# A change to a kernel

A Trainium2 kernel in raw Bass. Each change is traced through the code before it is run; then its result is given, and at the end why.

## The inputs

From the reference program:

~~~python
kernel_name = 'mk_gnn_preln_d4_gnn_r16_a962d7'
~~~

The reference program's inputs, by name, type and shape:

~~~text
x: float32 [6250, 128]
src: int32 [100000]
dst: int32 [100000]
edge_attr_3: float32 [100000, 3]
L0_gnn_W1: float32 [128, 128]
L0_gnn_b1: float32 [128]
L0_gnn_W2: float32 [128, 128]
L0_gnn_b2: float32 [128]
L2_gnn_W: float32 [128, 128]
L2_gnn_b: float32 [128]
L3_gnn_W1: float32 [131, 128]
L3_gnn_b1: float32 [128]
L3_gnn_W2: float32 [128, 128]
L3_gnn_b2: float32 [128]
L3_gnn_gamma: float32 [128]
L3_gnn_beta: float32 [128]
~~~

## The kernel

This version passes the check below. Parts that the changes do not touch are left out, as marked.

~~~python
import math
import concourse.bass as bass
from concourse import mybir
from contextlib import ExitStack
P = 128
N_NODES = 6250
N_EDGES = 100000
D_EDGE = 3
TILES = 4
CHUNK = TILES * P
CHUNKS = math.ceil(N_EDGES / CHUNK)
DST_ROW = CHUNK // 2
DST_ROWS = CHUNKS * CHUNK // DST_ROW
BLOCKS = math.ceil(N_NODES / P)
GROUP = 4
NB = math.ceil(BLOCKS / GROUP) * GROUP
GROUPS = NB // GROUP
STEPS = CHUNKS + BLOCKS - 1
# ... lines 19 to 21 left out
PIECE = NB // PIECES
NORM_GROUPS = 6
UNROLL = 4
WINDOWS = STEPS // UNROLL
LONG = 12
HOTS = 4
LOADED = 8
CAPS = 8
CAP_DIM = P // CAPS
# ... lines 31 to 36 left out
CONV1, CONV2, CAPS1, CAPS2, CAPS3, MEAN, EDGE = range(7)
# ... lines 38 to 42 left out
def build(nc, x_in, src_in, dst_in, dst_rows_in, row_last_in, last_row_in, last_col_in, attr_rows, w1, b1, w2, b2, w_mean, b_mean,
# ... lines 44 to 50 left out
    with ctx:
        def sb(name, shape, dt=fp32):
            return ctx.enter_context(nc.sbuf_tensor(name, shape, dt))
        def psum(name, shape, dt=fp32):
            return ctx.enter_context(nc.psum_tensor(name, shape, dt))
# ... lines 56 to 59 left out
        acc = sb("acc", [P, NB, P])
        u_parts = sb("u_parts", [P, NB, 3, P], bf16)
        deg = sb("deg", [P, NB])
        dinv = sb("dinv", [P, NB])
        rdeg = sb("rdeg", [P, NB])
# ... lines 65 to 67 left out
        caps_sq = sb("caps_sq", [P, NB * CAPS])
        wide = sb("wide", [P, 2, GROUP, P])
# ... lines 70 to 82 left out
        prob_n = sb("prob_n", [P, HOTS, TILES * CAPS])
# ... lines 84 to 89 left out
        iota = sb("iota", [P, 256])
# ... lines 91 to 97 left out
        before = sb("before", [P, 2, 256])
# ... lines 99 to 101 left out
        node_id = sb("node_id", [P, NB])
        found = sb("found", [P, NB])
        found_i = sb("found_i", [P, NB], i32)
        below = sb("below", [P, NB])
        first_edge = sb("first_edge", [P, NB + 1])
        next_row = sb("next_row", [P, P])
        next_block = sb("next_block", [P, P])
        ident = sb("ident", [P, P])
        ident16 = sb("ident16", [P, P], bf16)
        ones = sb("ones", [P, P])
# ... lines 112 to 118 left out
        B2 = sb("B2", [P, P])
        BM = sb("BM", [P, P])
        BE = sb("BE", [P, P])
        BO = sb("BO", [P, P])
        GA = sb("GA", [P, P])
        BT = sb("BT", [P, P])
        ps_sum = [psum(f"ps_sum{i}", [P, 512]) for i in range(2)]
        ps_c = [psum(f"ps_c{i}", [P, TILES * P]) for i in range(2)]
        ps_t = [bank[:, :].bitcast(bf16)[:, 0:TILES * P] for bank in ps_c]
        ps_u = [psum(f"ps_u{i}", [P, TILES * P]) for i in range(2)]
        ps_a = psum("ps_a", [P, TILES * P])
# ... lines 130 to 137 stand in the diff
                                          .rearrange("p (t f) -> p t f", f=P) for i in range(4))
        tables = {p: nc.dram_tensor(f"table{p}", [NB * P, P], fp32, kind="Internal").ap() for p in GATHERS}
        hot_rows = nc.dram_tensor("hot_rows", [STEPS, P, 2 * TILES * P], bf16, kind="Internal").ap()
        z_rows = nc.dram_tensor("z_rows", [CHUNKS, P, TILES * P], fp32, kind="Internal").ap()
# ... lines 142 to 164 left out
        hot_ready = sem("hot_ready")
        hot16_ready = sem("hot16_ready")
        hots_saved = [sem(f"hots_saved{k}") for k in range(HOTS)]
# ... lines 168 to 182 left out
        msg_ready = sem("msg_ready")
# ... lines 184 to 190 left out
        win_out = sem("win_out")
# ... lines 192 to 205 left out
        win_rows_ready = sem("win_rows_ready")
# ... lines 207 to 229 left out
        ENGINE = mybir.EngineType
# ... lines 231 to 239 left out
        def ring_at(chunk, p=CAPS1):
# ... lines 241 to 272 left out
        def over_steps(eng, engine, body, lag, unroll=UNROLL, fixed=1, reach=None):
            reach = lag if reach is None else reach
            window = UNROLL * max(1, math.ceil(reach / UNROLL))
            def rounds(s0, k0, n, back):
                chunks = chunks_of(engine, s0 - back if back else s0, back + n)
                for k, s in enumerate(steps_from(eng, s0, n)):
                    body(s, k0 + k, lambda d, k=k: chunks[back + k - d], lambda d, s=s: not s.fixed or s + 0 >= d)
            heads = next(n for n in range(max(fixed, window // UNROLL, math.ceil(lag / UNROLL)), STEPS) if (STEPS - n * UNROLL) % unroll == 0)
            for head in range(heads):
                rounds(head * UNROLL, head * UNROLL, UNROLL, min(head * UNROLL, window))
            with eng.Fori(0, (STEPS - heads * UNROLL) // unroll) as g:
                rounds(g * unroll + heads * UNROLL, heads * UNROLL, unroll, window)
            if lag:
                chunks = chunks_of(engine, STEPS - window, window)
                for k, s in enumerate(steps_from(eng, STEPS, lag)):
                    body(s, STEPS + k, lambda d, k=k: chunks[window + k - d], lambda d, k=k: d > k)
        def on(k, age):
            return (k - age) % UNROLL == 0
        def blocks_at(eng, s, age, chunk):
            at = s.back(age)
            first = block_of(at, chunk(age))
            return ds(first if at.fixed else eng.snap(first), GROUP)
        def starts(s, age):
            return s.fixed and s + 0 == age
        assert GROUPS % 2 == 1 and UNROLL % HOTS == 0
        def message(eng, buf, chunk, shares):
# ... lines 299 to 305 stand in the diff
        assert LOADED == len(hot_pairs) == 2 * UNROLL and STEPS % LOADED == UNROLL
        def hots_there(s, n):
            at = s + 0 if s.fixed else UNROLL + s.k
            used = (n - 1) * (STEPS // LOADED + (at % LOADED < STEPS % LOADED))
            count = 16 * (at // LOADED + 1 + used)
            return count if s.fixed else s.at((LOADED, count - 16 * UNROLL // LOADED))
# ... lines 312 to 320 left out
        def near(b):
            half, at = divmod(b, NB // 2)
            place = acc[:, :, :].rearrange("p b f -> p (b f)") if half == 0 else \
# ... lines 324 to 335 left out
        def _(sp):
# ... lines 337 to 357 left out
            for p in PASSES:
                loads = p in (CAPS2, CAPS3)
                if p in (CONV1, MEAN):
                    source = acc if p == CONV1 else h
                    for i, (g0, g1) in enumerate(CUTS):
# ... lines 363 to 369 left out
                        sp.dma_start(tables[p].rearrange("(b p) f -> p b f", p=P)[:, b0:b1, :],
                                     source[:, b0:b1, :]).then_inc(table_stored, 16)
# ... lines 372 to 446 left out
        def _(pool):
# ... lines 448 to 455 left out
            nc.gpsimd.memset(ones[:, :], 1.0).then_inc(consts_ready, 1)
            nc.gpsimd.memset(next_row[:, :], 0.0).then_inc(ident_ready, 1)
            nc.gpsimd.memset(next_block[:, :], 0.0).then_inc(ident_ready, 1)
            nc.gpsimd.memset(ident[:, :], 0.0).then_inc(ident_ready, 1)
            nc.gpsimd.memset(ident16[:, :], 0.0).then_inc(ident_ready, 1)
            pool.wait_ge(ident_ready, 4)
            for m, base in ((ident, 0), (ident16, 0), (next_row, -1), (next_block, P - 1)):
# ... lines 463 to 473 left out
            def messages(m):
                G = STEPS * (CAPS1 + m)
                def body(s, k, chunk, have):
                    if k % 2 == 0:
                        at = k % HOTS
                        pool.wait_ge(exp_inverted, s + (G + 2))
                        pool.wait_ge(msg_ready, s + (G - 2))
                        nc.gpsimd.tensor_tensor(
                            prob_n[:, at:at + 2, :].rearrange("p i (t c) -> p (i t) c", c=CAPS),
                            prob[:, at:at + 2, :].rearrange("p i (t c) -> p (i t) c", c=CAPS),
                            psums[:, at:at + 2, :].rearrange("p i t -> p (i t)").unsqueeze(2)
# ... lines 485 to 491 stand in the diff
                slots = SLOTS[p]
                if before_this:
                    pool.wait_ge(slot_free, before_this)
                if p in (CONV1, MEAN):
# ... lines 496 to 510 left out
        def _(pe):
            pe.wait_ge(before_ready, 1)
            for g in range(2):
                last = nc.tensor.matmul(ps_a[:, 0:256], lhsT=ones[:, :], rhs=before[:, g, :],
                                        start=(g == 0), stop=(g == 1))
            last.then_inc(chunks_summed, 1)
            pe.wait_ge(ident_ready, 8)
            for i, (b0, b1) in enumerate(DEG_PARTS):
                pe.wait_ge(first_ready, i + 1)
                nc.tensor.matmul(ps_b[:, b0:b1], lhsT=next_row[:, :], rhs=first_edge[:, b0:b1],
                                 start=True, stop=False)
                nc.tensor.matmul(ps_b[:, b0:b1], lhsT=next_block[:, :], rhs=first_edge[:, b0 + 1:b1 + 1],
                                 start=False, stop=True).then_inc(next_first, 1)
            pe.wait_ge(w_loaded, N_W)
            def turn(s, m, age):
# ... lines 526 to 529 left out
                for t in range(GROUP):
                    last = nc.tensor.transpose(ps_a[:, t * P:(t + 1) * P], win_in[:, t, :], ident[:, :])
                last.then_inc(win_turned, UNROLL)
            def multiply(s, m, age, weights):
                at = s.back(age)
                pe.wait_ge(win_copied, at + (STEPS * m + UNROLL))
                if m or not starts(s, age):
                    pe.wait_ge(win_out, at + STEPS * m)
                for t in range(GROUP):
                    last = nc.tensor.matmul(ps_b[:, t * P:(t + 1) * P], lhsT=win_t[:, t, :],
                                            rhs=weights[:, :], start=True, stop=True)
                last.then_inc(win_mm, UNROLL)
            def turn_rows(s, age):
                at = s.back(age)
                pe.wait_ge(win_normed, at + (STEPS + UNROLL))
                if not starts(s, age):
                    pe.wait_ge(row_copied, at + 0)
                for t in range(GROUP):
                    last = nc.tensor.transpose(ps_c[0][:, t * P:(t + 1) * P], win_h[:, t, :], ident[:, :])
                last.then_inc(row_turned, UNROLL)
            def multiply_rows(s, age):
                at = s.back(age)
                pe.wait_ge(row_copied, at + UNROLL)
                if not starts(s, age):
                    pe.wait_ge(win_rows_ready, at + STEPS)
                for t in range(GROUP):
                    last = nc.tensor.matmul(ps_c[1][:, t * P:(t + 1) * P], lhsT=row_t[:, t, :],
                                            rhs=WE[:, :], start=True, stop=True)
                last.then_inc(row_mm, UNROLL)
            def sum_step(s, k, p, rows, sums=ps_sum):
                pe.wait_ge(hot_ready, s + (1 + STEPS * p))
                if not (s.fixed and s + STEPS * p < len(sums)):
                    pe.wait_ge(step_added, s + (STEPS * p + 1 - len(sums)))
                for t in range(TILES):
                    last = nc.tensor.matmul(sums[k % len(sums)][:, 0:P], lhsT=onehot[:, k % HOTS, t, :],
                                            rhs=rows(t), start=(t == 0), stop=(t == TILES - 1))
                last.then_inc(step_summed, 1)
            def plain_pass(p, m, weights):
                def body(s, k, chunk, have):
                    if have(0):
                        pe.wait_ge(landed, in_range(chunk(0)) + (1 + CHUNKS * p))
                        rows = ring_of(p)[:, ds(ring_at(chunk(0), p), TILES * P)]
                        sum_step(s, k, p, lambda t: rows[:, t * P:(t + 1) * P], plain_sums)
                    if on(k, 7) and have(7):
                        turn(s, m, 7)
                    if on(k, 8) and have(8):
                        multiply(s, m, 8, weights)
                    if p == MEAN and on(k, 13) and have(13):
                        turn_rows(s, 13)
                    if p == MEAN and on(k, 14) and have(14):
                        multiply_rows(s, 14)
                over_steps(pe, ENGINE.PE, body, 14 if p == MEAN else 8, reach=0)
            def caps_pass(n, p):
                G = STEPS * p
                lag = SUM_LAG[p]
                def body(s, k, chunk, have):
                    if have(0):
                        if p == CAPS1:
                            pe.wait_ge(hot16_ready, s + (G + 1))
                            for t in range(TILES):
                                last = nc.tensor.transpose(ps_t[k % 2][:, t * P:(t + 1) * P],
                                                           hots[:, k % HOTS, 0, t * P:(t + 1) * P],
                                                           ident16[:, :])
                            last.then_inc(turned, 1)
# ... lines 594 to 599 left out
                        for t in range(TILES):
                            for i in range(3):
                                last = nc.tensor.matmul(
                                    ps_u[k % 2][:, t * P:(t + 1) * P],
                                    lhsT=hot_pairs[k % (HOTS if p == CAPS1 else LOADED)][:, 1, t * P:(t + 1) * P],
                                    rhs=parts[:, i * P:(i + 1) * P], start=(i == 0), stop=(i == 2))
                        last.then_inc(u_ready, 1)
                    if have(lag):
                        pe.wait_ge(msg_ready, s + (G + 1 - lag))
# ... lines 609 to 611 left out
            def edge_pass():
                G = STEPS * EDGE
                def body(s, k, chunk, have):
# ... lines 615 to 620 left out
                    if have(2):
                        pe.wait_ge(msg_ready, s + (G - 1))
# ... lines 623 to 637 left out
            plain_pass(MEAN, 2, WM)
            edge_pass()
        @block.scalar
        def _(act):
            roots = [0]
            def root(buf):
                roots[0] += 1
                act.wait_ge(root_in, roots[0])
                nc.scalar.activation(buf, buf, ACT.Sqrt).then_inc(root_out, 1)
            def copy_turned(s, m, age):
# ... lines 648 to 651 left out
                nc.scalar.activation(win_t.rearrange("p t f -> p (t f)"), ps_a[:, :], ACT.Copy)\
                  .then_inc(win_copied, UNROLL)
            def copy_rows(s, age):
                at = s.back(age)
                act.wait_ge(row_turned, at + UNROLL)
                if not starts(s, age):
                    act.wait_ge(row_mm, at + 0)
                nc.scalar.activation(row_t.rearrange("p t f -> p (t f)"), ps_c[0][:, :], ACT.Copy)\
                  .then_inc(row_copied, UNROLL)
            def root_window(s, n, age):
                at = s.back(age)
# ... lines 663 to 673 stand in the diff
            def store_window(s, place, rows, ready, count):
                act.wait_ge(ready, count)
                act.dma_start(place, rows).then_inc(rows_stored, 16)
            def plain_pass(p, m):
                def rows_of(q, win):
                    return tables[q].rearrange("(b p) f -> p b f", p=P)[:, win, :]
                def body(s, k, chunk, have):
                    if on(k, 7) and have(7):
                        copy_turned(s, m, 7)
                    if p == CONV1 and on(k, 12) and have(12):
                        win = blocks_at(act, s, 12, chunk)
                        store_window(s, rows_of(CONV2, win), h[:, win, :], win_out, s.back(12) + UNROLL)
                    if p != CONV1 and on(k, 11) and have(11):
                        root_window(s, m - 1, 11)
                    if p != CONV1 and on(k, 12) and have(12):
                        win = blocks_at(act, s, 12, chunk)
                        if p == MEAN:
# ... lines 691 to 694 left out
                        norm_window(s, m - 1, 12, (acc if p == CONV2 else h)[:, win, :], win, ACT.Relu)
                        if p == CONV2:
                            act.wait_ge(win_normed, s.back(12) + UNROLL)
                            nc.scalar.activation(win_sq.rearrange("p t f -> p (t f)"),
                                                 win_h.rearrange("p t f -> p (t f)"), ACT.Square)\
# ... lines 700 to 706 stand in the diff
                    if p == CONV2 and on(k, 14) and have(14):
                        win = blocks_at(act, s, 14, chunk)
                        store_window(s, rows_of(CAPS1, win), win_h, win_rows_ready, s.back(14) + UNROLL)
                    if p == MEAN and on(k, 15) and have(15):
                        win = blocks_at(act, s, 15, chunk)
                        store_window(s, rows_of(EDGE, win), win_rows, win_rows_ready,
                                     s.back(15) + (STEPS + UNROLL))
                over_steps(act, ENGINE.Activation, body, {CONV1: 12, CONV2: 14, MEAN: 15}[p])
            norms = [0]
            def norm_rows(source, to, func=ACT.Relu, groups=NORM_GROUPS):
# ... lines 717 to 721 left out
                norm_groups(source, to, func, 0, groups)
            def norm_groups(source, to, func, g0, g1):
                with act.Fori(g0, g1) as g:
                    norm_group(source, to, func, g)
            def norm_group(source, to, func, g):
                for t in range(GROUP):
                    last = nc.scalar.activation(group_block(to, g, t), group_block(source, g, t), func,
                                                bias=group_block(shift_cols, g, t),
                                                scale=group_block(rstd_cols, g, t))
                last.then_inc(blocks_normed, 1)
            rstd_cols, shift_cols = (small[:, i, :].unsqueeze(2) for i in (3, 4))
            def norm_caps(n, buf, parts=True):
# ... lines 734 to 736 left out
                def roots_of(q):
                    act.wait_ge(caps_summed, PIECES * (n - 1) + q + 1)
                    cols = caps_sq[:, q * PIECE * CAPS:(q + 1) * PIECE * CAPS]
                    nc.scalar.activation(cols, cols, ACT.Sqrt).then_inc(caps_rooted, 1)
# ... lines 741 to 772 left out
            for n, p in enumerate((CAPS1, CAPS2, CAPS3)):
                G = STEPS * p
# ... lines 775 to 778 left out
                def save(s, k):
                    act.wait_ge(hot_t_ready, s + (G + 1))
                    act.dma_start(hot_rows[ds(s + 0, 1), :, :].rearrange("s p n -> (s p) n"),
                                  hots[:, k % HOTS, :, :].rearrange("p i n -> p (i n)"))\
                       .then_inc(hots_saved[k % HOTS], 16)
                def body(s, k, have, first=False, n=n, p=p, G=G):
                    if have(0) and p == CAPS1:
                        if not first:
                            act.wait_ge(hots_saved[k % HOTS], s.in_rounds(16, 0))
                        act.wait_ge(hot_ready, s + (G + 1))
                        nc.scalar.activation(hots[:, k % HOTS, 0, :],
                                             onehot[:, k % HOTS, :, :].rearrange("p t f -> p (t f)"),
                                             ACT.Copy).then_inc(hot16_ready, 1)
# ... lines 792 to 803 left out
                    if p != CAPS1 and have(1):
                        act.wait_ge(hots_loaded[(k - 1) % LOADED], hots_there(s.back(1), n))
                        act.wait_ge(step_summed, s + (G - HOTS))
# ... lines 807 to 812 left out
                if p != CAPS1:
                    if p == CAPS2:
                        for k in range(HOTS):
                            act.wait_ge(hots_saved[k], 16 * (STEPS // HOTS))
# ... lines 817 to 828 left out
                body(steps_from(act, STEPS, 1)[0], UNROLL, lambda d: d > 0)
                norm_caps(n + 1, x, p != CAPS3)
            norm_rows(x, h)
            plain_pass(MEAN, 2)
            norm_groups(h, x, ACT.Relu, 0, GROUPS)
            act.sem_inc(attr_t_ready, STEPS * EDGE)
            act.sem_inc(msg_ready, STEPS)
            G = STEPS * EDGE
            def body(s, k, chunk, have):
                if have(0):
# ... lines 839 to 841 left out
                    nc.scalar.activation(attr_t[0:TILES * D_EDGE, k % 2, :],
                                         attr[:, ds((chunk(0) % FAR) * P, P)], ACT.Copy)\
                      .then_inc(attr_t_ready, 1)
                if have(1):
# ... lines 846 to 848 left out
                    nc.scalar.activation(msg[:, (k - 1) % 2, :], zu[:, (k - 1) % 2, :], ACT.Gelu)\
                      .then_inc(msg_ready, 1)
                if on(k, 8) and have(8):
                    copy_turned(s, 3, 8)
# ... lines 853 to 859 stand in the diff
                                 win_rows_ready, s.back(16) + (2 * STEPS + UNROLL))
            over_steps(act, ENGINE.Activation, body, 16)
        @block.vector
        def _(dve):
            links = [0]
            V = nc.vector
            def link(ins):
                links[0] += 1
                ins.then_inc(chain, 1)
                dve.wait_ge(chain, links[0])
            def each_group(body, first=0):
                with dve.Fori(first, GROUPS) as g:
                    for t in range(GROUP):
                        last = body(g, t)
                    last.then_inc(chain, 1)
# ... lines 875 to 880 left out
            def per_row(rows, shape):
                return rows.unsqueeze(2).to_broadcast(shape)
            def per_feature(tile, n):
                return tile[:, :].unsqueeze(1).to_broadcast([P, n, P])
# ... lines 885 to 887 left out
            def layernorm(source, to):
# ... lines 889 to 896 left out
                V.tensor_scalar(var, diff, 1.0 / P, LN_EPS, ALU.mult, ALU.add).then_inc(root_in, 1)
                root()
                link(V.reciprocal(rstd, var))
                V.scalar_tensor_tensor(out=shift, in0=total, scalar=-0.5, in1=rstd, op0=ALU.mult,
                                       op1=ALU.mult).then_inc(moments_ready, 1)
                norms[0] += 1
                if source is None:
                    return
                dve.wait_ge(moments_ready, norms[0])
                each_group(lambda g, t: V.tensor_scalar(
                    group_block(to, g, t), group_block(source, g, t),
                    group_block(small[:, 3, :].unsqueeze(2), g, t),
                    group_block(small[:, 4, :].unsqueeze(2), g, t), ALU.mult, ALU.add), NORM_GROUPS)
                own = to[:, NORM_GROUPS * GROUP:, :]
                link(V.tensor_scalar(own, own, 0.0, None, ALU.max))
                dve.wait_ge(blocks_normed, NORMED[norms[0]])
            def read_window(s, m, p, age, into):
# ... lines 914 to 917 left out
                into(win_in).then_inc(win_read, UNROLL)
                dve.wait_ge(win_read, at + (STEPS * m + UNROLL))
            def product_of(s, m, age):
# ... lines 921 to 930 stand in the diff
                dve.wait_ge(win_out, at + (STEPS * m + UNROLL))
                V.memset(small[:, 7, 0:1], 0.0)
                for t in range(GROUP):
                    last = V.bn_stats(stats[:, t, :], rows[:, t, :])
                last.then_inc(win_counted, UNROLL)
# ... lines 936 to 939 left out
                V.tensor_tensor(total, mean_e, mean_o, ALU.add)
                V.tensor_tensor(var, var_e, var_o, ALU.add).then_inc(win_spread, UNROLL)
                dve.wait_ge(win_spread, done)
                V.tensor_tensor(square, diff, diff, ALU.mult).then_inc(win_squared, UNROLL)
                dve.wait_ge(win_squared, done)
                V.scalar_tensor_tensor(out=diff, in0=square, scalar=P / 4.0, in1=var, op0=ALU.mult,
                                       op1=ALU.add).then_inc(win_mixed, UNROLL)
                dve.wait_ge(win_mixed, done)
                V.tensor_scalar(var, diff, 1.0 / P, LN_EPS, ALU.mult, ALU.add).then_inc(win_var, UNROLL)
            def window_scales(s, n, age, cols):
                done = s.back(age) + (STEPS * n + UNROLL)
                dve.wait_ge(win_root, done)
                V.reciprocal(small[:, 3, cols], small[:, 2, 0:GROUP]).then_inc(win_inverted, UNROLL)
                dve.wait_ge(win_inverted, done)
                V.scalar_tensor_tensor(out=small[:, 4, cols], in0=small[:, 0, 0:GROUP], scalar=-0.5,
                                       in1=small[:, 3, cols], op0=ALU.mult, op1=ALU.mult)\
                 .then_inc(win_moments, UNROLL)
            def mark(done):
                V.tensor_scalar(small[:, 7, 0:1], small[:, 6, 0:1], 1.0, None, ALU.mult)\
                 .then_inc(done, 1)
            def rows(buf, win):
                return per_row(buf[:, win], [P, GROUP, P])
            def hot(s, k, chunk, p):
                row0 = s + 0
                if not (s.fixed and s + STEPS * p < HOTS):
                    dve.wait_ge(step_summed, s + (STEPS * p + 1 - HOTS))
# ... lines 966 to 972 stand in the diff
                if not s.fixed:
                    place = dve.snap(place)
                at = ds(place, P)
                dve.wait_ge(step_summed, s + (STEPS * p + 1))
                if not (s.fixed and s + STEPS * p == 0):
                    dve.wait_ge(step_added, s + STEPS * p)
                to = sums_in[p][:, at]
                V.tensor_tensor(to, sums[k % len(sums)][:, 0:P], to, ALU.add)\
                 .then_inc(step_added, 1)
            def plain_pass(p, window, lag):
                ahead = len(plain_sums) - 1
                def body(s, k, chunk, have):
# ... lines 985 to 989 left out
                over_steps(dve, ENGINE.DVE, body, lag)
# ... lines 991 to 993 left out
            V.memset(first_edge[:, NB:NB + 1], 0.0)
            link(V.tensor_copy(row_last, row_last_i))
            for q in range(GROUPS):
                for b in range(q * GROUP, (q + 1) * GROUP):
                    at = b % PIECE * DST_ROWS
                    last = V.tensor_scalar(less_rows[:, at:at + DST_ROWS], row_last, node_id[:, b:b + 1],
# ... lines 1000 to 1015 left out
            V.tensor_copy(chunk_tab[:, :], ps_a[0:1, 0:256]).then_inc(tabs_ready, 1)
# ... lines 1017 to 1024 left out
            def nearest(q):
                dve.wait_ge(near_in[q], 16 * GROUP)
                for b in range(q * GROUP, (q + 1) * GROUP):
                    at = b % PIECE * DST_ROW
                    last = V.tensor_scalar(less[:, at:at + DST_ROW], near(b), node_id[:, b:b + 1], 0.0,
                                           ALU.is_lt, ALU.add, accum_out=below[:, b:b + 1])
                link(last)
            def degrees(i, known):
                b0, b1 = DEG_PARTS[i]
                cols = slice(b0 + i, known)
                V.scalar_tensor_tensor(out=first_edge[:, cols], in0=found[:, cols], scalar=float(DST_ROW),
                                       in1=below[:, cols], op0=ALU.mult, op1=ALU.add).then_inc(first_ready, 1)
# ... lines 1037 to 1040 left out
                V.tensor_scalar(small[:, 5, part], deg[:, part], 1.0, None, ALU.add).then_inc(root_in, 1)
                V.tensor_scalar(no_edge[:, part], deg[:, part], 0.0, None, ALU.is_equal)
                link(V.tensor_scalar(small[:, 6, part], deg[:, part], 1.0, None, ALU.max))
                V.reciprocal(rdeg[:, part], small[:, 6, part])
            def scaled_rows(i):
                part = slice(*DEG_PARTS[i])
                root()
                link(V.reciprocal(dinv[:, part], small[:, 5, part]))
                for g0, g1 in CUTS[2 * i:2 * i + 2]:
                    cut = slice(g0 * GROUP, g1 * GROUP)
                    dve.wait_ge(blocks_normed, g1)
                    V.tensor_tensor(acc[:, cut, :], h[:, cut, :],
                                    per_row(dinv[:, cut], [P, (g1 - g0) * GROUP, P]), ALU.mult)\
# ... lines 1054 to 1061 left out
            degrees(1, NB)
            scaled_rows(1)
            dve.wait_ge(table_stored, 16 * len(CUTS))
            def conv1_window(s, k, chunk, have):
# ... lines 1066 to 1078 stand in the diff
            def conv2_window(s, k, chunk, have):
# ... lines 1080 to 1086 stand in the diff
                    V.tensor_tensor(acc[:, win, :], x[:, win, :], product, ALU.add).then_inc(win_out, UNROLL)
                    window_moments(s, 1, 0, 11, acc[:, win, :])
                if on(k, 12) and have(12):
# ... lines 1090 to 1101 stand in the diff
                    dve.wait_ge(win_caps_max, done)
                    V.reciprocal(cols, cols).then_inc(win_caps_inv, UNROLL)
                    dve.wait_ge(win_caps_inv, done)
                    V.tensor_tensor(caps, caps, per_row(cols, [P, GROUP * CAPS, CAP_DIM]), ALU.mult)\
                     .then_inc(win_rows_ready, UNROLL)
            plain_pass(CONV2, conv2_window, 14)
            def norm_caps(n, buf):
                def sums(q):
                    dve.wait_ge(squared, PIECES * (n - 1) + q + 1)
                    V.tensor_reduce(cols(q), piece(tmp, q).rearrange("p b (c d) -> p (b c) d", d=CAP_DIM),
                                    AX, ALU.add).then_inc(caps_summed, 1)
                def cols(q):
                    return caps_sq[:, q * PIECE * CAPS:(q + 1) * PIECE * CAPS]
                def divide(q):
                    dve.wait_ge(caps_rooted, PIECES * (n - 1) + q + 1)
                    link(V.tensor_scalar(cols(q), cols(q), 1e-12, None, ALU.max))
                    link(V.reciprocal(cols(q), cols(q)))
                    caps = piece(buf, q).rearrange("p b (c d) -> p (b c) d", d=CAP_DIM)
                    V.tensor_tensor(caps, caps, per_row(cols(q), [P, PIECE * CAPS, CAP_DIM]), ALU.mult)\
# ... lines 1121 to 1127 left out
            def make_parts(n, source):
                for i, q in PART_ORDER:
                    dve.wait_ge(part_out, len(PART_ORDER) * n + PART_ORDER.index((i, q)) + 1)
                    if i == 0:
                        to, rest = piece(x, q), piece(source, q)
# ... lines 1133 to 1137 left out
            def caps_pass(n, p):
                G = STEPS * p
                lag = SUM_LAG[p] + 1
                def body(s, k, chunk, have):
                    one, two = (k - 1) % 2, (k - 2) % 2
                    def sum_exps():
                        dve.wait_ge(prob_ready, s + (G - 1))
                        V.tensor_reduce(psums[:, two, :],
                                        prob[:, two, :].rearrange("p (t c) -> p t c", c=CAPS), AX, ALU.add)\
                         .then_inc(exp_summed, 1)
                    def invert():
                        dve.wait_ge(exp_summed, s + (G - 1))
# ... lines 1150 to 1156 stand in the diff
                    def sum_pair():
                        at = (k - 3) % HOTS
                        dve.wait_ge(prob_ready, s + (G - 1))
                        dve.wait_ge(share_ready, s + (G - 5))
                        V.tensor_reduce(psums[:, at:at + 2, :],
                                        prob[:, at:at + 2, :].rearrange("p i (t c) -> p i t c", c=CAPS),
                                        AX, ALU.add).then_inc(exp_summed, 2)
                    def invert_pair():
                        at = (k - 3) % HOTS
# ... lines 1166 to 1172 left out
                    if have(1):
                        place = ring_at(chunk(1))
                        if not s.fixed:
# ... lines 1176 to 1178 left out
                        V.tensor_tensor(zu[:, one, :], ps_u[one][:, :],
                                        ring_flat[:, ds(place, TILES * P)], ALU.mult)\
# ... lines 1181 to 1185 left out
                    if have(1):
# ... lines 1187 to 1189 left out
                        V.tensor_reduce(logit[:, one, :],
                                        zu[:, one, :].rearrange("p (c d) -> p c d", d=CAP_DIM), AX, ALU.add)\
# ... lines 1192 to 1195 left out
                        invert_pair()
                    if p != CAPS1 and s.fixed and s.s0 == 0 and k == 2:
                        dve.wait_ge(acc_started, PIECES * (n + 1))
                    if have(lag):
# ... lines 1200 to 1206 stand in the diff
                dve.sem_inc(done, STEPS * CAPS1)
            make_parts(0, h)
            for n, p in enumerate((CAPS1, CAPS2, CAPS3)):
                if p == CAPS1:
# ... lines 1211 to 1216 left out
            link(V.tensor_tensor(x[:, :, :], x[:, :, :], acc[:, :, :], ALU.add))
            for b in range(NB):
                last = V.bn_stats(stats[:, b, :], x[:, b, :])
            link(last)
            layernorm(x, h)
            mark(table_ready)
            link(V.tensor_tensor(acc[:, :, :], h[:, :, :], per_row(no_edge[:, :], [P, NB, P]), ALU.mult))
            dve.wait_ge(table_stored, 32 * len(CUTS))
            def mean_window(s, k, chunk, have):
# ... lines 1226 to 1232 stand in the diff
                    dve.wait_ge(win_normed, s.back(11) + STEPS)
                    V.scalar_tensor_tensor(out=h[:, win, :], in0=product, scalar=0.0, in1=x[:, win, :],
                                           op0=ALU.max, op1=ALU.add).then_inc(win_out, UNROLL)
                    window_moments(s, 2, 1, 11, h[:, win, :])
                if on(k, 12) and have(12):
                    window_scales(s, 1, 12, blocks_at(dve, s, 12, chunk))
                if on(k, 15) and have(15):
                    at = s.back(15)
                    dve.wait_ge(row_mm, at + UNROLL)
                    dve.wait_ge(rows_stored, at.in_rounds(16, 16 * WINDOWS * 2))
                    V.tensor_tensor(win_rows, ps_c[1][:, :].rearrange("p (t f) -> p t f", f=P),
                                    per_feature(BE, GROUP), ALU.add).then_inc(win_rows_ready, UNROLL)
            plain_pass(MEAN, mean_window, 15)
            V.memset(acc[:, :, :], 0.0).then_inc(acc_started, 1)
            dve.wait_ge(blocks_normed, NORMED[3])
            for b in range(NB):
                last = V.scalar_tensor_tensor(out=x[:, b, :], in0=BO[:, :], scalar=deg[:, b:b + 1],
                                              in1=x[:, b, :], op0=ALU.mult, op1=ALU.add)
            link(last)
            link(V.tensor_tensor(h[:, :, :], h[:, :, :], BT[:, :].unsqueeze(1).to_broadcast([P, NB, P]),
                                 ALU.add))
            dve.sem_inc(pre_ready, STEPS * EDGE)
            G = STEPS * EDGE
            def edge_body(s, k, chunk, have):
# ... lines 1257 to 1259 left out
                if have(1):
                    dve.wait_ge(landed, in_range(chunk(1)) + (1 + CHUNKS * EDGE))
                    if have(3):
                        dve.wait_ge(msg_ready, s + (G - 2))
                    dve.wait_ge(attr_mm, s + G)
                    V.tensor_tensor(zu[:, one, :], ps_u[one][:, :],
                                    ring_of(EDGE)[:, ds(ring_at(chunk(1), EDGE), TILES * P)], ALU.add)\
                     .then_inc(pre_ready, 1)
                if have(3):
                    add_step(s.back(3), k - 3, chunk(3), EDGE)
# ... lines 1270 to 1276 stand in the diff
                    V.tensor_tensor(win_y, x[:, win, :], product_of(s, 3, 11), ALU.add)\
                     .then_inc(win_out, UNROLL)
                    window_moments(s, 3, 2, 11, win_y)
                if on(k, 13) and have(13):
                    window_scales(s, 2, 13, slice(0, GROUP))
                if on(k, 15) and have(15):
# ... lines 1283 to 1293 stand in the diff
    import numpy as np
    import concourse.bacc as bacc
    from concourse.bass_utils import run_bass_kernel_spmd as run
    nc = bacc.Bacc("TRN2", target_bir_lowering=False, num_devices=1)
# ... lines 1298 to 1302 left out
    x = np.zeros((NB * P, P), given["x"].dtype)
# ... lines 1304 to 1307 left out
    last = np.full((2 * P,), nowhere, dst.dtype)
    last[:CHUNKS] = dst[CHUNK - 1::CHUNK]
    attr = np.zeros((CHUNKS * CHUNK, D_EDGE), given["edge_attr_3"].dtype)
    attr[:N_EDGES] = given["edge_attr_3"]
    arrays = {
        "x": x.reshape(NB, P, P).transpose(1, 0, 2).reshape(P, NB * P),
# ... lines 1314 to 1332 left out
~~~

## The check

Each version is built for the chip and then run in the instruction-level simulator with its race detector on. The run must end, and the outputs must be finite and agree with the reference within bounds. A version can fail by a data race, a semaphore race, a deadlock, NaN or inf, wrong values, a read of memory that it has not written, or a refusal by the build. The simulator fills memory that was never written with NaN and refuses most reads of bytes that still belong to an earlier tile.

## Change 1, to the kernel above

~~~diff
--- before.py
+++ after.py
@@ -130,8 +130,14 @@
         ps_b = psum("ps_b", [P, TILES * P])
         plain_sums = (ps_sum[0], ps_sum[1], ps_u[0], ps_u[1])
         assert UNROLL % len(plain_sums) == 0 and HOTS >= len(plain_sums)
+        iota_p = ps_sum[0][:, P:2 * P]
+        dinv_p = ps_sum[0][:, 2 * P:2 * P + NB]
+        rdeg_p = ps_sum[0][:, 3 * P:3 * P + NB]
+        one_p = ps_sum[0][:, 4 * P - 1:4 * P]
+        caps_p = ps_sum[1][:, P:P + GROUP * CAPS]
+        share_p = [ps_sum[1][:, (2 + i) * P:(2 + i) * P + TILES * CAPS] for i in range(2)]
         win_in = wide[:, 0, :, :]
-        win_sum = wide[:, 1, :, :]
+        edge_h, edge_sum = (ps_c[i][:, :].rearrange("p (t f) -> p t f", f=P) for i in (1, 0))
         win_t = wide_t[:, 0, :, :]
         row_t = wide_t[:, 1, :, :]
         win_h, win_sq, win_y, win_rows = (hots[:, i, :, :].rearrange("p i n -> p (i n)").bitcast(fp32)
@@ -299,7 +305,7 @@
             return eng.tensor_tensor(
                 msg[:, buf, :].rearrange("p (c d) -> p c d", d=CAP_DIM),
                 ring_flat[:, ds(ring_at(chunk), TILES * P)].rearrange("p (c d) -> p c d", d=CAP_DIM),
-                prob_n[:, shares, :].unsqueeze(2).to_broadcast([P, TILES * CAPS, CAP_DIM]), ALU.mult)
+                shares.unsqueeze(2).to_broadcast([P, TILES * CAPS, CAP_DIM]), ALU.mult)
         hot_pairs = [hots[:, i, :, :] for i in range(HOTS)] + \
             [w[:, i, :, :].rearrange("p t f -> p (t f)").bitcast(bf16).rearrange("p (i n) -> p i n", i=2)
              for w in (wide, wide_t) for i in range(2)]
@@ -485,7 +491,7 @@
                             .to_broadcast([P, 2 * TILES, CAPS]), ALU.mult).then_inc(share_ready, 2)
                     pool.wait_ge(step_summed, s + (G - 1))
                     pool.wait_ge(share_ready, s + (G + 1))
-                    message(nc.gpsimd, k % 2, chunk(0), k % HOTS).then_inc(msg_ready, 1)
+                    message(nc.gpsimd, k % 2, chunk(0), prob_n[:, k % HOTS, :]).then_inc(msg_ready, 1)
                 over_steps(pool, ENGINE.Pool, body, 0, LONG)
             for n, p in enumerate(GATHERS):
                 before_this = CHUNKS * p
@@ -663,11 +669,11 @@
                 act.wait_ge(win_var, at + (STEPS * n + UNROLL))
                 nc.scalar.activation(small[:, 2, 0:GROUP], small[:, 2, 0:GROUP], ACT.Sqrt)\
                   .then_inc(win_root, UNROLL)
-            def norm_window(s, n, age, source, cols, func):
+            def norm_window(s, n, age, source, cols, func, into=win_h):
                 at = s.back(age)
                 act.wait_ge(win_moments, at + (STEPS * n + UNROLL))
                 for t in range(GROUP):
-                    last = nc.scalar.activation(win_h[:, t, :], source[:, t, :], func,
+                    last = nc.scalar.activation(into[:, t, :], source[:, t, :], func,
                                                 bias=shift_cols[:, cols, :][:, t, :],
                                                 scale=rstd_cols[:, cols, :][:, t, :])
                 last.then_inc(win_normed, UNROLL)
@@ -700,7 +706,7 @@
                               .then_inc(win_squares, UNROLL)
                     if p == CONV2 and on(k, 13) and have(13):
                         act.wait_ge(win_caps_sum, s.back(13) + UNROLL)
-                        nc.scalar.activation(caps_sq[:, 0:GROUP * CAPS], caps_sq[:, 0:GROUP * CAPS], ACT.Sqrt)\
+                        nc.scalar.activation(caps_p, caps_p, ACT.Sqrt)\
                           .then_inc(win_caps_root, UNROLL)
                     if p == MEAN and on(k, 13) and have(13):
                         copy_rows(s, 13)
@@ -853,7 +859,7 @@
                 if on(k, 12) and have(12):
                     root_window(s, 2, 12)
                 if on(k, 14) and have(14):
-                    norm_window(s, 2, 14, win_y, slice(0, GROUP), ACT.Identity)
+                    norm_window(s, 2, 14, win_y, slice(0, GROUP), ACT.Identity, edge_h)
                 if on(k, 16) and have(16):
                     win = blocks_at(act, s, 16, chunk)
                     store_window(s, out.rearrange("p (b f) -> p b f", f=P)[:, win, :], win_rows,
@@ -921,10 +927,11 @@
                 dve.wait_ge(win_mm, s.back(age) + (STEPS * m + UNROLL))
                 return ps_b[:, :].rearrange("p (t f) -> p t f", f=P)
             def biased(s, m, age, bias):
-                V.tensor_tensor(win_sum, product_of(s, m, age), per_feature(bias, GROUP), ALU.add)\
+                product = product_of(s, m, age)
+                V.tensor_tensor(product, product, per_feature(bias, GROUP), ALU.add)\
                  .then_inc(win_biased, UNROLL)
                 dve.wait_ge(win_biased, s.back(age) + (STEPS * m + UNROLL))
-                return win_sum
+                return product
             def window_moments(s, m, n, age, rows):
                 at = s.back(age)
                 done = at + (STEPS * n + UNROLL)
@@ -966,7 +973,7 @@
                 V.scalar_tensor_tensor(out=onehot[:, k % HOTS, :, :],
                                        in0=per_row(dst[:, ds(chunk * TILES, TILES)], [P, TILES, P]),
                                        scalar=minus_row0[:, ds(row0, 1)],
-                                       in1=iota[:, 0:P].unsqueeze(1).to_broadcast([P, TILES, P]),
+                                       in1=iota_p.unsqueeze(1).to_broadcast([P, TILES, P]),
                                        op0=ALU.add, op1=ALU.is_equal).then_inc(hot_ready, 1)
             def add_step(s, k, chunk, p, sums=ps_sum):
                 place = block_of(s, chunk) * P
@@ -1066,13 +1073,17 @@
                 if on(k, 6) and have(6):
                     win = blocks_at(dve, s, 6, chunk)
                     read_window(s, 0, CONV1, 6,
-                                lambda into: V.tensor_tensor(into, acc[:, win, :], rows(dinv, win), ALU.mult))
+                                lambda into: V.tensor_tensor(into, acc[:, win, :], rows(dinv_p, win), ALU.mult))
                 if on(k, 11) and have(11):
                     win = blocks_at(dve, s, 11, chunk)
                     product = biased(s, 0, 11, B1)
                     if not starts(s, 11):
                         dve.wait_ge(rows_stored, s.back(11).in_rounds(16, 0))
                     V.tensor_tensor(h[:, win, :], product, rows(dinv, win), ALU.mult).then_inc(win_out, UNROLL)
+            V.tensor_copy(dinv_p, dinv[:, :])
+            V.tensor_copy(rdeg_p, rdeg[:, :])
+            V.tensor_copy(one_p, ones[:, 0:1])
+            link(V.tensor_copy(iota_p, iota[:, 0:P]))
             dve.wait_ge(w_loaded, N_W)
             plain_pass(CONV1, conv1_window, 11)
             dve.wait_ge(rows_stored, 16 * WINDOWS)
@@ -1080,7 +1091,7 @@
                 if on(k, 6) and have(6):
                     win = blocks_at(dve, s, 6, chunk)
                     read_window(s, 1, CONV2, 6,
-                                lambda into: V.tensor_tensor(into, h[:, win, :], rows(dinv, win), ALU.mult))
+                                lambda into: V.tensor_tensor(into, h[:, win, :], rows(dinv_p, win), ALU.mult))
                 if on(k, 11) and have(11):
                     win = blocks_at(dve, s, 11, chunk)
                     product = biased(s, 1, 11, B2)
@@ -1090,12 +1101,12 @@
                     window_scales(s, 0, 12, blocks_at(dve, s, 12, chunk))
                 if on(k, 13) and have(13):
                     dve.wait_ge(win_squares, s.back(13) + UNROLL)
-                    V.tensor_reduce(caps_sq[:, 0:GROUP * CAPS],
+                    V.tensor_reduce(caps_p,
                                     win_sq.rearrange("p t (c d) -> p (t c) d", d=CAP_DIM), AX, ALU.add)\
                      .then_inc(win_caps_sum, UNROLL)
                 if on(k, 14) and have(14):
                     done = s.back(14) + UNROLL
-                    cols = caps_sq[:, 0:GROUP * CAPS]
+                    cols = caps_p
                     caps = win_h.rearrange("p t (c d) -> p (t c) d", d=CAP_DIM)
                     dve.wait_ge(win_caps_root, done)
                     V.tensor_scalar(cols, cols, 1e-12, None, ALU.max).then_inc(win_caps_max, UNROLL)
@@ -1150,7 +1161,7 @@
                         V.reciprocal(psums[:, two, :], psums[:, two, :]).then_inc(exp_inverted, 1)
                     def share():
                         dve.wait_ge(exp_inverted, s + (G - 1))
-                        V.tensor_tensor(prob_n[:, two, :].rearrange("p (t c) -> p t c", c=CAPS),
+                        V.tensor_tensor(share_p[two].rearrange("p (t c) -> p t c", c=CAPS),
                                         prob[:, two, :].rearrange("p (t c) -> p t c", c=CAPS),
                                         per_row(psums[:, two, :], [P, TILES, CAPS]), ALU.mult)\
                          .then_inc(share_ready, 1)
@@ -1200,7 +1211,7 @@
                         add_step(s.back(lag), k - lag, chunk(lag), p)
                     if have(2) and p == CAPS1:
                         dve.wait_ge(share_ready, s + (G - 1))
-                        message(V, two, chunk(2), two).then_inc(msg_ready, 1)
+                        message(V, two, chunk(2), share_p[two]).then_inc(msg_ready, 1)
                 over_steps(dve, ENGINE.DVE, body, lag, UNROLL if p == CAPS1 else LONG)
                 dve.wait_ge(step_added, STEPS * (p + 1))
             for done in (zu_ready, logit_ready, msg_ready, share_ready, exp_summed, exp_inverted):
@@ -1226,7 +1237,7 @@
                 if on(k, 6) and have(6):
                     win = blocks_at(dve, s, 6, chunk)
                     read_window(s, 2, MEAN, 6,
-                                lambda into: V.tensor_tensor(into, acc[:, win, :], rows(rdeg, win), ALU.mult))
+                                lambda into: V.tensor_tensor(into, acc[:, win, :], rows(rdeg_p, win), ALU.mult))
                 if on(k, 11) and have(11):
                     win = blocks_at(dve, s, 11, chunk)
                     product = biased(s, 2, 11, BM)
@@ -1270,7 +1281,9 @@
                 if on(k, 6) and have(6):
                     win = blocks_at(dve, s, 6, chunk)
                     read_window(s, 3, EDGE, 6,
-                                lambda into: V.tensor_scalar(into, acc[:, win, :], 1.0, None, ALU.mult))
+                                lambda into: V.tensor_tensor(
+                                    into, acc[:, win, :], one_p.unsqueeze(2).to_broadcast([P, GROUP, P]),
+                                    ALU.mult))
                 if on(k, 11) and have(11):
                     win = blocks_at(dve, s, 11, chunk)
                     dve.wait_ge(win_normed, s.back(11) + STEPS * 2)
@@ -1283,11 +1296,11 @@
                     at = s.back(15)
                     win = blocks_at(dve, s, 15, chunk)
                     dve.wait_ge(win_normed, at + (STEPS * 2 + UNROLL))
-                    V.tensor_tensor(win_sum, win_h, per_feature(GA, GROUP), ALU.mult)\
+                    V.tensor_tensor(edge_sum, edge_h, per_feature(GA, GROUP), ALU.mult)\
                      .then_inc(win_biased, UNROLL)
                     dve.wait_ge(win_biased, at + (STEPS * 3 + UNROLL))
                     dve.wait_ge(rows_stored, at.in_rounds(16, 16 * WINDOWS * 3))
-                    V.tensor_tensor(win_rows, win_sum, h[:, win, :], ALU.add).then_inc(win_rows_ready, UNROLL)
+                    V.tensor_tensor(win_rows, edge_sum, h[:, win, :], ALU.add).then_inc(win_rows_ready, UNROLL)
             over_steps(dve, ENGINE.DVE, edge_body, 15)
             dve.wait_ge(step_added, STEPS * (EDGE + 1))
 def kernel(**inputs):
~~~

### Trace

1. The hunks in order.
 - Setup: new PSUM names in spare columns. `iota_p`, `dinv_p`, `rdeg_p` and `one_p` lie in `ps_sum[0]`; `caps_p` and `share_p` lie in `ps_sum[1]`. `edge_h` is `ps_c[1]`, `edge_sum` is `ps_c[0]`, and `win_sum` is gone.
 - `message`: takes the shares operand itself. Pool passes `prob_n[:, k % HOTS, :]`.
 - ACT: `norm_window` gains `into`; the CONV2 square root works on `caps_p`; the edge norm writes `edge_h`.
 - DVE `biased`: works in place in `ps_b`.
 - DVE `hot`: reads `iota_p`.
 - DVE CONV1, CONV2 and MEAN windows: scale by `dinv_p` or `rdeg_p`. Four copies fill the constants before CONV1.
 - DVE CONV2 capsules: use `caps_p`. CAPS1 `share` and `message` use `share_p`.
 - DVE edge: multiplies by `one_p`; its last stage uses `edge_h` and `edge_sum`.

2. Columns. BLOCKS = ceil(6250/128) = 49 and NB = 52. In `ps_sum[0]`: matmul output 0..127, `iota_p` 128..255, `dinv_p` 256..307, `rdeg_p` 384..435, `one_p` 511. In `ps_sum[1]`: output 0..127, `caps_p` 128..159, `share_p` 256..287 and 384..415. No bytes overlap, and 512 fp32 are exactly one 2 KiB bank.

3. Do the constants survive the matmuls? `sum_step` uses `sums[...][:, 0:P]` with `start=(t == 0)`. The Trainium skill's PSUM page says that the first matmul clears written-bits over the whole bank but not data. No printed matmul names columns 128 and up in these banks, so the values stay.

4. Operand legality. VectorE may take one tensor input from PSUM. `read_window` has `acc` or `h` in SBUF and `dinv_p` in PSUM. `biased` has `ps_b` and an SBUF bias. CONV1's last multiply keeps the SBUF `dinv` beside a PSUM `product`. `hot` has `dst`, an SBUF scalar and `iota_p`. The edge end has `edge_h` with `GA`, then `edge_sum` with `h`. `message` has the ring and `share_p`; capsule scaling has `win_h` and `caps_p`. Each has one PSUM tensor input. PSUM writes are in fp32 views, since `psum` defaults to fp32. Pool's `message` still gets `prob_n`, so GpSimd sees no PSUM operand.

5. First writes. DVE copies `dinv_p`, `rdeg_p`, `one_p`, then `link(V.tensor_copy(iota_p, ...))`, whose chain wait comes after all four. CONV1's first `hot` follows. `ones` is a Pool memset with `consts_ready`; the matching DVE wait is not in the printed lines, so nothing rests on it. `caps_p` is written by the reduce with `win_caps_sum`, waited on by ACT; `share_p` is written before `share_ready`.

6. `biased` in place: could PE overwrite `ps_b` too early? `multiply` has `pe.wait_ge(win_out, at + STEPS * m)`, and `win_out` is incremented by the instruction that consumes `product`. For the window at 4, PE waits for the window at 0 to have emitted 4. Between the two DVE instructions stands `dve.wait_ge(win_biased, ...)`. Ordered both ways.

7. `edge_h` reuse: ACT's next norm waits on `win_moments` of the next window. DVE issues that at age 13 of the next window, two steps after it read the old one at age 15, and VectorE's queue is strict FIFO. The first `edge_sum` write follows MEAN's `row_mm` waits, and those follow `row_copied`. Left-out parts of the edge pass on PE are not printed, so whether `ps_c` has another user there is unseen.

8. `share_p` reuse: the write for step k+2 follows the message of step k on DVE. Its bytes have no other engine.

9. Now the banks. Is DVE's `iota_p` read ordered against PE's write to the same bank? `hot` only has `dve.wait_ge(step_summed, s + (STEPS * p + 1 - HOTS))`, with HOTS = 4, and skips it for the first four steps of CONV1. PE's `sum_step` waits on `hot_ready` of its own step and on `step_added` for four sums back.
 - First trip: `hot(0)` makes `hot_ready` 1. PE may then start step 0 into `ps_sum[0]` once `landed` allows. DVE's `hot(1)` has no wait on step 0's sum and reads `ps_sum[0]` columns 128..255.
 - Middle trip: at s = 9 the wait is `step_summed >= 6`, so steps 0..5 are done. Step 8, k % 4 = 0, may be writing `ps_sum[0]` while `hot(9)` reads it.
 - Last trips of the pass keep the same distance. A wait on `step_summed` in an `add_step` for an earlier step bounds the sums up to that step only; for this bank the gap between `hot(s)` and sums s-3..s-1 stays open unless the left-out body adds each sum before the next hot. A loop with `hot` ahead of the sums is the reason for four hot buffers.

10. Does that matter with disjoint columns? The Trainium skill's PSUM page says that two engines on one bank and 32-partition quadrant collide whatever the columns, that nothing arbitrates, and that semaphores must guard by bank. Both accesses cover all 128 partitions. Before the change `iota` lay in SBUF, so the pair is new.

11. Further pairs of the kind. `read_window` reads `dinv_p` in `ps_sum[0]` at age 6, while PE may sum the present step there. ACT's square root of `caps_p` and DVE's reduce into it touch `ps_sum[1]`, which PE writes at k % 4 = 1. They are also two engines against PE with only the capsule semaphores between them. In CAPS1, `share` writes `share_p` in `ps_sum[1]` while PE sums into it on odd steps; `share` waits only on `exp_inverted`. In the edge pass `one_p` has the same trouble.

12. Weighing. Bytes, values, operand rules and semaphore counts all hold in the printed lines, and the one new wait, in `link`, cannot block, since its own copy increments `chain`. What stands is the bank sharing: DVE and ACT touch `ps_sum[0]` and `ps_sum[1]` with no order against PE's matmuls, first at `hot(1)` against the sum of step 0. If the detector compares only bytes, the change would pass; if it judges by bank, the forecast is a PSUM bank conflict in CONV1.

Verdict before the run: it fails with a data race (chance of passing: 36 in 100).

### Result

The version failed with a data race.

~~~text
PsumBankConflict: PSUM bank conflict (core 0): PE WRITE(ps_sum0) and the earlier DVE READ(ps_sum0) both use PSUM bank 0, partitions 0-31, and nothing orders them: the earlier instruction is DVE instruction #220 and engine PE is only synchronized with DVE instructions through #217.
Prior Instruction I-23471 : DVE TensorScalarPtr out=[dt.float32@onehot_set+1536:[[2048, 128], [1, 512]]] in=[dt.float32@dst_set:R[DVE_tmp_23476][[784, 128], [1, 4], [0, 128]], dt.float32@minus_row0_set+3:[[256, 128], [1, 1]], dt.float32@ps_sum0_set+128:[[512, 128], [0, 4], [1, 128]]] op0=AluOpType.add reverse0=False op1=AluOpType.is_equal reverse1=False apply_transpose=False is_tensor_scalar_addr=False is_scalar_tensor_tensor=True is_tensor_tensor_scan=False negate_second_output=False  update:S[hot_ready]++1
Current Instruction I-15775 :  PE Matmult out=[dt.float32@ps_sum0_set:[[512, 128], [1, 128]]] in=[dt.float32@u_parts_set:R[PE_tmp_15773][[9984, 128], [1, 128]], dt.float32@onehot_set:[[2048, 128], [1, 128]]] start_tensor_calc=True stop_tensor_calc=False tile_size=(128, 128) tile_position=(0, 0) 
~~~

## Trying a fix

Steps 9 to 11 found it: `onehot_set+1536` is `hot(3)`, DVE #220, reading `iota_p` in bank 0 beside PE's `sums[0]`, synchronized only through #217. Each constant needs a bank PE leaves alone in its pass: likely `ps_c` in CONV1/CONV2, `ps_b` in CAPS1; otherwise SBUF.

~~~diff
--- before.py
+++ after.py
@@ -131,10 +131,8 @@
         plain_sums = (ps_sum[0], ps_sum[1], ps_u[0], ps_u[1])
         assert UNROLL % len(plain_sums) == 0 and HOTS >= len(plain_sums)
-        iota_p = ps_sum[0][:, P:2 * P]
-        dinv_p = ps_sum[0][:, 2 * P:2 * P + NB]
-        rdeg_p = ps_sum[0][:, 3 * P:3 * P + NB]
-        one_p = ps_sum[0][:, 4 * P - 1:4 * P]
-        caps_p = ps_sum[1][:, P:P + GROUP * CAPS]
-        share_p = [ps_sum[1][:, (2 + i) * P:(2 + i) * P + TILES * CAPS] for i in range(2)]
+        iota_p = ps_c[0][:, 0:P]
+        dinv_p = ps_c[0][:, P:P + NB]
+        caps_p = ps_c[1][:, 0:GROUP * CAPS]
+        share_p = [ps_b[:, i * P:i * P + TILES * CAPS] for i in range(2)]
         win_in = wide[:, 0, :, :]
         edge_h, edge_sum = (ps_c[i][:, :].rearrange("p (t f) -> p t f", f=P) for i in (1, 0))
@@ -974,5 +972,6 @@
                                        in0=per_row(dst[:, ds(chunk * TILES, TILES)], [P, TILES, P]),
                                        scalar=minus_row0[:, ds(row0, 1)],
-                                       in1=iota_p.unsqueeze(1).to_broadcast([P, TILES, P]),
+                                       in1=(iota_p if p in (CONV1, CONV2) else iota[:, 0:P])
+                                       .unsqueeze(1).to_broadcast([P, TILES, P]),
                                        op0=ALU.add, op1=ALU.is_equal).then_inc(hot_ready, 1)
             def add_step(s, k, chunk, p, sums=ps_sum):
@@ -1082,6 +1081,4 @@
                     V.tensor_tensor(h[:, win, :], product, rows(dinv, win), ALU.mult).then_inc(win_out, UNROLL)
             V.tensor_copy(dinv_p, dinv[:, :])
-            V.tensor_copy(rdeg_p, rdeg[:, :])
-            V.tensor_copy(one_p, ones[:, 0:1])
             link(V.tensor_copy(iota_p, iota[:, 0:P]))
             dve.wait_ge(w_loaded, N_W)
@@ -1238,5 +1235,5 @@
                     win = blocks_at(dve, s, 6, chunk)
                     read_window(s, 2, MEAN, 6,
-                                lambda into: V.tensor_tensor(into, acc[:, win, :], rows(rdeg_p, win), ALU.mult))
+                                lambda into: V.tensor_tensor(into, acc[:, win, :], rows(rdeg, win), ALU.mult))
                 if on(k, 11) and have(11):
                     win = blocks_at(dve, s, 11, chunk)
@@ -1282,7 +1279,5 @@
                     win = blocks_at(dve, s, 6, chunk)
                     read_window(s, 3, EDGE, 6,
-                                lambda into: V.tensor_tensor(
-                                    into, acc[:, win, :], one_p.unsqueeze(2).to_broadcast([P, GROUP, P]),
-                                    ALU.mult))
+                                lambda into: V.tensor_scalar(into, acc[:, win, :], 1.0, None, ALU.mult))
                 if on(k, 11) and have(11):
                     win = blocks_at(dve, s, 11, chunk)
~~~

In CONV1 and CONV2 only DVE touches `ps_c[0]`; DVE and ACT alternate on `ps_c[1]` through `win_caps_sum` and `win_caps_root`. `share_p` follows the last `win_mm` wait, and MEAN's PE work follows a later `hot_ready`. PE's CAPS1 transposes overwrite `iota_p` and `dinv_p` only after their last use. No semaphore count changes. The main risk is an unprinted PE use of `ps_c` in the edge pass, or of `ps_b` in CAPS1. Chance of passing: 77 in 100.

The patched version passed the check.

The run confirms that the fault is gone in the simulator and that no left-out line upsets the new banks there, the risk that the try had named; nothing was run on a chip. The patch cures the fault with no added wait. It gives up part of the change: `rdeg_p` and `one_p` go, and `hot` reads `iota` from SBUF outside CONV1 and CONV2. No run tested the `dinv_p`, `caps_p` or `share_p` moves alone.

## Why change 1 failed

The deciding rule stands in the Trainium skill's PSUM page: two engines that access one bank and one 32-partition quadrant at the same time collide, whatever the columns. Before the change `hot` read `iota` in SBUF, where the matmuls never write, so it needed no order against the sums beyond its one-hot buffers.

A chip would be harmed where the accesses overlap: the PSUM page reports error 1004 and wrong reads. That is not run.

The trace in hindsight. Step 9 decided it, with step 10 supplying the bank rule. One detail of step 11 is false: `on(k, 6)` holds at k % 4 = 2, and the present step's sum then goes to `ps_u[0]`, so only another step's sum, one with k % 4 = 0, can meet the `dinv_p` read in `ps_sum[0]`. Step 9's example is `hot(1)`; the reported read is that of step 3, which the same missing wait leaves open. Its count at s = 9, 9 + 1 - 4 = 6, holds.

The result settles step 12's doubt: between two engines in PSUM the detector judges by bank and 32-partition quadrant, not only by bytes. It also shows that the left-out loop body of step 9 did not order the pair. Step 9's reason for four hot buffers was a guess. The further pairs of step 11 were not reported; the patched version moves `dinv_p`, `caps_p` and `share_p` out of `ps_sum` and drops `one_p`, so no run shows whether each was a fault.

To carry over. When constants or scratch are moved into spare columns of a PSUM bank that another engine still uses, check every access to them against that engine's accesses by bank and quadrant. Either order each such pair, as by waits, direct or through other waits, or keep the data in SBUF or in a bank or quadrant that the other engine leaves alone meanwhile; disjoint columns are no protection.
